# A change to a kernel

A Trainium2 kernel in raw Bass. Each change is traced through the code before it is run; then its result is given, and at the end why.

## The inputs

From the reference program:

~~~python
kernel_name = 'mk_cond_resid_d4_seqx_r2_62f061'
~~~

The reference program's inputs, by name, type and shape:

~~~text
x: float32 [2, 2048, 512]
cond_1024: float32 [2, 512]
L0_cond_Wx: float32 [512, 512]
L0_cond_Wh: float32 [512, 512]
L0_cond_b: float32 [512]
L2_cond_W_ih: float32 [512, 512]
L2_cond_W_hh: float32 [512, 512]
L2_cond_b_ih: float32 [512]
L2_cond_b_hh: float32 [512]
L3_cond_Wz: float32 [1024, 512]
L3_cond_bz: float32 [512]
L3_cond_Wr: float32 [1024, 512]
L3_cond_br: float32 [512]
L3_cond_Wh: float32 [1024, 512]
L3_cond_bh: float32 [512]
L3_cond_Wp: float32 [512, 512]
L3_cond_bp: float32 [512]
~~~

## The kernel

This version passes the check below.

~~~python
import concourse.bass as bass
from concourse import mybir
from contextlib import ExitStack
B, T, D = 2, 2048, 512
P = 128
QUAD = 32
NJ = P // QUAD
KT = D // P
STEPS = QUAD // B
ROWS = STEPS * B
CHUNKS = T // STEPS
PROP = 4
LAG = 2
GROUPS = STEPS // PROP
HALF = STEPS // 2
PARTS = 3
def cond_resid_kernel(nc, xT, condT, w_rnn_x, w_rnn_h, b_rnn, w_ih, w_hh, b_ih, b_hh,
                      w_rc_x, w_z_x, w_r_h, w_z_h, w_c_h, b_rcz, w_p, b_p, rnn_spill, gates_spill, out):
    fp32, bf16 = mybir.dt.float32, mybir.dt.bfloat16
    ALU = mybir.AluOpType
    ACT = mybir.ActivationFunctionType
    ctx = ExitStack()
    with ctx:
        def sb(name, *free, dtype=fp32):
            return ctx.enter_context(nc.sbuf_tensor(name, [P, *free], dtype))[:]
        def sem(name):
            return ctx.enter_context(nc.semaphore(name))
        rnn_x = sb("rnn_x", KT, D)
        rnn_h = sb("rnn_h", KT, NJ, P)
        rnn_h_parts = sb("rnn_h_parts", KT, NJ, PARTS, P, dtype=bf16)
        ih = sb("ih", KT, D)
        hh = sb("hh", KT, D)
        rc_x = sb("rc_x", KT, NJ, 2 * P)
        z_x = sb("z_x", KT, D)
        r_h = sb("r_h", KT, D)
        z_h = sb("z_h", KT, D)
        c_h = sb("c_h", KT, D)
        prop_w = sb("prop_w", KT, D)
        bias_ih = sb("bias_ih", KT)
        bias_hh = sb("bias_hh", KT)
        bias_rnn = sb("bias_rnn", P)
        bias_rcz = sb("bias_rcz", 3, P)
        bias_p = sb("bias_p", P)
        zeros = sb("zeros", QUAD)
        cond = sb("cond", KT, B)
        ones = sb("ones", QUAD)
        x_next = sb("x_next", KT, ROWS)
        x_mid = sb("x_mid", KT, ROWS)
        rnn_hist = sb("rnn_hist", KT, ROWS)
        rnn_rows = sb("rnn_rows", P)
        gates_rows = sb("gates_rows", 3, P)
        rnn_seeds = sb("rnn_seeds", STEPS, PARTS, P)
        gates_seeds = sb("gates_seeds", STEPS, 3, P)
        x1 = sb("x1", KT, ROWS)
        qx = sb("qx", KT, ROWS)
        qx_half = sb("qx_half", 2, ROWS)
        qx_sum = sb("qx_sum", ROWS)
        logit = sb("logit", ROWS)
        top = sb("top", STEPS)
        shifted = sb("shifted", ROWS)
        expd = sb("expd", ROWS)
        denom = sb("denom", STEPS)
        inv = sb("inv", STEPS)
        weight = sb("weight", ROWS)
        weight1 = sb("weight1", ROWS)
        x2 = sb("x2", KT, ROWS)
        mid_T = sb("mid_T", KT, ROWS)
        mid_pre = sb("mid_pre", KT, ROWS)
        mid_tanh = sb("mid_tanh", KT, ROWS)
        x3_new = sb("x3_new", KT, ROWS)
        x3 = sb("x3", KT, ROWS)
        y = sb("y", KT, ROWS)
        h_term = sb("h_term", KT, B)
        h_term_a = sb("h_term_a", KT, B)
        h_term_T = sb("h_term_T", KT, QUAD)
        l_parts = sb("l_parts", KT, PARTS, B, dtype=bf16)
        l_rest = sb("l_rest", KT, B)
        l_T = sb("l_T", PARTS * P)
        l_pre = sb("l_pre", KT, B)
        r_tanh, z_tanh = sb("r_tanh", KT, B), sb("z_tanh", KT, B)
        h_half = sb("h_half", KT, B)
        rh = sb("rh", KT, B)
        one_less_z = sb("one_less_z", KT, B)
        h_prop = sb("h_prop", KT, B)
        scan_mul = sb("scan_mul", KT, B, 2)
        scan_add = sb("scan_add", KT, B, 2)
        gru_hist = sb("gru_hist", STEPS, KT, B, 2)
        def bank(name):
            return ctx.enter_context(nc.psum_tensor(name, [P, 512], fp32))
        ps_r, ps_z, ps_c, ps_l, ps_p, ps_logit, ps_mid, ps_proj = (
            bank(n) for n in ("ps_r", "ps_z", "ps_c", "ps_l", "ps_p", "ps_logit", "ps_mid", "ps_proj"))
        r_T, z_T, c_T, p_T = (ps[:, P:2 * P].rearrange("p (k r) -> p k r", k=KT) for ps in (ps_r, ps_z, ps_c, ps_p))
        loaded_rnn, loaded_ih, loaded_gru = sem("loaded_rnn"), sem("loaded_ih"), sem("loaded_gru")
        x_next_loaded, x_mid_loaded, stored = sem("x_next_loaded"), sem("x_mid_loaded"), sem("stored")
        banks_clear, banks_open, ones_set, states_set = sem("banks_clear"), sem("banks_open"), sem("ones_set"), sem("states_set")
        h_term_product, h_term_T_done = sem("h_term_product"), sem("h_term_T_done")
        h_term_a_done, h_term_ready = sem("h_term_a_done"), sem("h_term_ready")
        l_seeded, l_product, l_T_done, l_pre_done, l_tanh_done = (
            sem(n) for n in ("l_seeded", "l_product", "l_T_done", "l_pre_done", "l_tanh_done"))
        l_high_done, l_rest_done, l_middle_done, l_ready = (sem(n) for n in ("l_high_done", "l_rest_done", "l_middle_done", "l_ready"))
        weight_parts = sem("weight_parts")
        r_seeded, r_product, r_T_done, r_tanh_done = (sem(n) for n in ("r_seeded", "r_product", "r_T_done", "r_tanh_done"))
        z_seeded, z_product, z_T_done, z_tanh_done = (sem(n) for n in ("z_seeded", "z_product", "z_T_done", "z_tanh_done"))
        c_seeded, c_product, c_T_done, c_tanh_done = (sem(n) for n in ("c_seeded", "c_product", "c_T_done", "c_tanh_done"))
        h_half_done, rh_ready, z_done, one_less_z_done, kept_done, h_ready = (
            sem(n) for n in ("h_half_done", "rh_ready", "z_done", "one_less_z_done", "kept_done", "h_ready"))
        p_seeded, p_product, p_T_done, p_ready = (sem(n) for n in ("p_seeded", "p_product", "p_T_done", "p_ready"))
        x1_done, qx_done, qx_half_done, qx_sum_done = (sem(n) for n in ("x1_done", "qx_done", "qx_half_done", "qx_sum_done"))
        logit_product, logit_done, top_done, shifted_done = (sem(n) for n in ("logit_product", "logit_done", "top_done", "shifted_done"))
        expd_done, denom_done, inv_done, weight_done = (sem(n) for n in ("expd_done", "denom_done", "inv_done", "weight_done"))
        weight1_done, x2_done, mid_product, mid_T_done = (sem(n) for n in ("weight1_done", "x2_done", "mid_product", "mid_T_done"))
        mid_pre_done, mid_tanh_done, x3_new_done, rc_in_product = (sem(n) for n in ("mid_pre_done", "mid_tanh_done", "x3_new_done", "rc_in_product"))
        rc_rows_done, z_in_product, z_rows_done = (sem(n) for n in ("rc_rows_done", "z_in_product", "z_rows_done"))
        rnn_in_product, rnn_rows_done = sem("rnn_in_product"), sem("rnn_rows_done")
        rnn_spilled, gates_spilled, seeds_clear = sem("rnn_spilled"), sem("gates_spilled"), sem("seeds_clear")
        rnn_fetched = [sem("rnn_fetched_0"), sem("rnn_fetched_1")]
        gates_fetched = [sem("gates_fetched_0"), sem("gates_fetched_1")]
        y_ready, x3_ready = sem("y_ready"), sem("x3_ready")
        def after(engine, semaphore, count):
            if not isinstance(count, int) or count > 0:
                engine.wait_ge(semaphore, count)
        def parts(i):
            if not isinstance(i, int):
                return True, True, True, True
            return i < CHUNKS, 1 <= i <= CHUNKS, LAG <= i, i + 2 < CHUNKS
        def next_rnn(i):
            return not isinstance(i, int) or i + 1 < CHUNKS
        def next_gru(i):
            return not isinstance(i, int) or LAG <= i + 1 < CHUNKS + LAG
        def last_step(i, u):
            return isinstance(i, int) and i == CHUNKS + LAG - 1 and u == STEPS - 1
        def all_iterations(engine, iteration):
            for i in range(LAG + 1):
                iteration(i)
            with engine.Fori(LAG + 1, CHUNKS - 2) as i:
                iteration(i)
            for i in range(CHUNKS - 2, CHUNKS + LAG):
                iteration(i)
        block = ctx.enter_context(nc.Block())
        @block.sync
        def _(sp):
            sp.dma_start(x_next[:, :, :], xT[0, :, :, :]).then_inc(x_next_loaded, 16)
            for tile, dram in ((rnn_x, w_rnn_x), (bias_rnn, b_rnn), (cond, condT), (rnn_h.rearrange("p k j n -> p k (j n)"), w_rnn_h)):
                sp.dma_start(tile, dram).then_inc(loaded_rnn, 16)
            sp.dma_start(x_mid[:, :, :], xT[0, :, :, :]).then_inc(x_mid_loaded, 16)
            for tile, dram in ((hh, w_hh), (bias_ih, b_ih), (bias_hh, b_hh), (ih, w_ih)):
                sp.dma_start(tile, dram).then_inc(loaded_ih, 16)
            def spill_rnn(chunk):
                sp.wait_ge(rnn_rows_done, chunk + 1)
                for half in range(2):
                    after(sp, rnn_fetched[half], 16 * B * chunk)
                sp.dma_start(rnn_spill, rnn_rows[:, :]).then_inc(rnn_spilled, 16)
            def fetch_rnn(chunk, half):
                steps = slice(HALF * half, HALF * (half + 1))
                sp.wait_ge(rnn_spilled, 16 * (chunk + 1))
                after(sp, l_seeded, STEPS * chunk - STEPS + HALF * (half + 1))
                for b in range(B):
                    sp.dma_start(rnn_seeds[b:P:QUAD, steps, 0, :], rnn_spill.rearrange("(j t b) n -> j t b n", j=NJ, b=B)[:, steps, b, :])\
                      .then_inc(rnn_fetched[half], 16)
            def fetch_gates(chunk, half):
                steps = slice(HALF * half, HALF * (half + 1))
                sp.wait_ge(gates_spilled, 16 * (chunk + 1))
                for seeded in (r_seeded, z_seeded, c_seeded):
                    after(sp, seeded, STEPS * chunk - STEPS + HALF * (half + 1))
                for b in range(B):
                    sp.dma_start(gates_seeds[b:P:QUAD, steps, :, :],
                                 gates_spill.rearrange("(j t b) g n -> j t b g n", j=NJ, b=B)[:, steps, b, :, :])\
                      .then_inc(gates_fetched[half], 16)
            sp.wait_ge(rnn_in_product, 1)
            sp.dma_start(x_next[:, :, :], xT[1, :, :, :]).then_inc(x_next_loaded, 16)
            sp.wait_ge(seeds_clear, 3)
            spill_rnn(0)
            fetch_rnn(0, 0)
            fetch_rnn(0, 1)
            for tile, dram in ((rc_x, w_rc_x), (z_x, w_z_x), (bias_rcz, b_rcz), (bias_p, b_p), (r_h, w_r_h), (z_h, w_z_h),
                               (c_h, w_c_h), (prop_w, w_p)):
                sp.dma_start(tile, dram).then_inc(loaded_gru, 16)
            def iteration(i):
                rnn, mid, gru, proj = parts(i)
                if proj:
                    sp.wait_ge(rnn_in_product, i + 2)
                    sp.dma_start(x_next[:, :, :], xT[i + 2, :, :, :]).then_inc(x_next_loaded, 16)
                if mid and (not isinstance(i, int) or i < CHUNKS):
                    sp.wait_ge(x1_done, i)
                    sp.dma_start(x_mid[:, :, :], xT[i, :, :, :]).then_inc(x_mid_loaded, 16)
                if next_rnn(i):
                    spill_rnn(i + 1)
                    fetch_rnn(i + 1, 0)
                if mid:
                    sp.wait_ge(rc_rows_done, i)
                    sp.wait_ge(z_rows_done, i)
                    for half in range(2):
                        after(sp, gates_fetched[half], 16 * B * (i - 1))
                    sp.dma_start(gates_spill, gates_rows[:, :, :]).then_inc(gates_spilled, 16)
                    fetch_gates(i - 1, 0)
                    fetch_gates(i - 1, 1)
                if next_rnn(i):
                    fetch_rnn(i + 1, 1)
                if gru:
                    sp.wait_ge(y_ready, i - LAG + 1)
                    sp.dma_start(out[i - LAG, :, :, :], y[:, :, :]).then_inc(stored, 16)
            all_iterations(sp, iteration)
            sp.wait_ge(stored, 16 * CHUNKS)
        @block.gpsimd
        def _(pool):
            tt = nc.gpsimd.tensor_tensor
            nc.gpsimd.memset(ones[:, :], 1.0).then_inc(ones_set, 1)
            nc.gpsimd.memset(rnn_seeds[:, :, :, :], 0.0).then_inc(seeds_clear, 1)
            nc.gpsimd.memset(gates_seeds[:, :, :, :], 0.0).then_inc(seeds_clear, 1)
            nc.gpsimd.memset(zeros[:, :], 0.0).then_inc(seeds_clear, 1)
            pool.wait_ge(loaded_rnn, 16 * 4)
            pool.wait_ge(loaded_ih, 16 * 4)
            pool.wait_ge(h_term_T_done, 1)
            tt(h_term_a[:, :, :], h_term_T[:, :, 0:B], bias_hh[:, :].unsqueeze(2).to_broadcast([P, KT, B]), ALU.add).then_inc(h_term_a_done, 1)
            pool.wait_ge(h_term_a_done, 1)
            tt(h_term[:, :, :], h_term_a[:, :, :], bias_ih[:, :].unsqueeze(2).to_broadcast([P, KT, B]), ALU.add).then_inc(h_term_ready, 1)
            pool.wait_ge(h_term_ready, 1)
            def by_time(tile):
                return tile.rearrange("p k (t b) -> p k t b", b=B)
            def iteration(i):
                rnn, mid, gru, proj = parts(i)
                if mid:
                    pool.wait_ge(l_tanh_done, STEPS * i)
                    pool.wait_ge(x_mid_loaded, 16 * i)
                    tt(x1[:, :, :], x_mid[:, :, :], rnn_hist[:, :, :], ALU.add).then_inc(x1_done, 1)
                    pool.wait_ge(x1_done, i)
                    for k in range(KT):
                        last = tt(qx[:, k, :].rearrange("p (t b) -> p t b", b=B), x1[:, k, :].rearrange("p (t b) -> p t b", b=B),
                                  cond[:, k, :].unsqueeze(1).to_broadcast([P, STEPS, B]), ALU.mult)
                    last.then_inc(qx_done, 1)
                    pool.wait_ge(qx_done, i)
                    tt(qx_half[:, :, :], qx[:, 0:2, :], qx[:, 2:4, :], ALU.add).then_inc(qx_half_done, 1)
                    pool.wait_ge(qx_half_done, i)
                    tt(qx_sum[:, :], qx_half[:, 0, :], qx_half[:, 1, :], ALU.add).then_inc(qx_sum_done, 1)
                    pool.wait_ge(top_done, i)
                    pair = logit[:, :].rearrange("p (t b) -> p t b", b=B)
                    tt(shifted[:, :].rearrange("p (t b) -> p t b", b=B), pair, top[:, :].unsqueeze(2).to_broadcast([P, STEPS, B]),
                       ALU.subtract).then_inc(shifted_done, 1)
                    pool.wait_ge(expd_done, i)
                    epair = expd[:, :].rearrange("p (t b) -> p t b", b=B)
                    tt(denom[:, :], epair[:, :, 0], epair[:, :, 1], ALU.add).then_inc(denom_done, 1)
                    pool.wait_ge(inv_done, i)
                    tt(weight[:, :].rearrange("p (t b) -> p t b", b=B), epair, inv[:, :].unsqueeze(2).to_broadcast([P, STEPS, B]),
                       ALU.mult).then_inc(weight_done, 1)
                    pool.wait_ge(weight_done, i)
                    tt(weight1[:, :], weight[:, :], ones[:, :], ALU.add).then_inc(weight1_done, 1)
                    pool.wait_ge(weight1_done, i)
                    tt(x2[:, :, :], x1[:, :, :], weight1[:, :].unsqueeze(1).to_broadcast([P, KT, ROWS]), ALU.mult).then_inc(x2_done, 1)
                    pool.wait_ge(mid_T_done, i)
                    for k in range(KT):
                        last = tt(mid_pre[:, k, :].rearrange("p (t b) -> p t b", b=B), mid_T[:, k, :].rearrange("p (t b) -> p t b", b=B),
                                  h_term[:, k, :].unsqueeze(1).to_broadcast([P, STEPS, B]), ALU.add)
                    last.then_inc(mid_pre_done, 1)
                    pool.wait_ge(mid_tanh_done, i)
                    tt(x3_new[:, :, :], x2[:, :, :], mid_tanh[:, :, :], ALU.add).then_inc(x3_new_done, 1)
                if gru:
                    pool.wait_ge(h_ready, STEPS * (i - LAG + 1))
                    after(pool, stored, 16 * (i - LAG))
                    for k in range(KT):
                        last = tt(y[:, k, :].rearrange("p (t b) -> p t b", b=B), x3[:, k, :].rearrange("p (t b) -> p t b", b=B),
                                  gru_hist[:, :, k, :, 1], ALU.add)
                    last.then_inc(y_ready, 1)
                    pool.wait_ge(y_ready, i - LAG + 1)
                if mid:
                    tt(x3[:, :, :], x2[:, :, :], mid_tanh[:, :, :], ALU.add).then_inc(x3_ready, 1)
                    pool.wait_ge(x3_ready, i)
            all_iterations(pool, iteration)
        @block.tensor
        def _(pe):
            def product(psum, rows, stationary, weights, width=P, tiles=range(KT)):
                for k in tiles:
                    for j in range(NJ):
                        last = nc.tensor.matmul(psum[QUAD * j:QUAD * j + rows, 0:width], stationary(k), weights(k, j),
                                                start=(k == 0), stop=(k == KT - 1))
                return last
            def seeded_product(psum, stationary, w):
                for k in range(KT):
                    for j in range(NJ):
                        last = nc.tensor.matmul(psum[QUAD * j:QUAD * j + B, 0:P], stationary(k), w[:, k, P * j:P * (j + 1)],
                                                start=False, stop=(k == KT - 1), skip_group_check=True)
                return last
            def rnn_product():
                for k in range(KT):
                    for j in range(NJ):
                        last = nc.tensor.matmul(ps_l[QUAD * j:QUAD * j + PARTS * B, 0:PARTS * P],
                                                l_parts[:, k, :, :].rearrange("p q b -> p (q b)"),
                                                rnn_h_parts[:, k, j, :, :].rearrange("p q n -> p (q n)"),
                                                start=False, stop=(k == KT - 1), skip_group_check=True)
                return last
            def open_bank(psum, width=P):
                for j in range(NJ):
                    last = nc.tensor.matmul(psum[QUAD * j:QUAD * (j + 1), 0:width], zeros[:, :], rnn_x[:, 0, 0:width], start=True, stop=True)
                return last
            def columns(w):
                return lambda k, j: w[:, k, P * j:P * (j + 1)]
            def project_rnn_input(chunk, tiles=range(KT)):
                if tiles[0] == 0:
                    pe.wait_ge(x_next_loaded, 16 * (chunk + 1))
                    after(pe, rnn_rows_done, chunk)
                last = product(ps_proj, ROWS, lambda k: x_next[:, k, :], columns(rnn_x), tiles=tiles)
                if tiles[-1] == KT - 1:
                    last.then_inc(rnn_in_product, 1)
            pe.wait_ge(banks_clear, 1)
            pe.wait_ge(loaded_rnn, 16 * 4)
            project_rnn_input(0)
            pe.wait_ge(seeds_clear, 3)
            open_bank(ps_l, PARTS * P).then_inc(banks_open, 1)
            for psum in (ps_p, ps_r, ps_z, ps_c):
                open_bank(psum).then_inc(banks_open, 1)
            project_rnn_input(1)
            pe.wait_ge(loaded_ih, 16 * 4)
            product(ps_mid, B, lambda k: cond[:, k, :], columns(hh)).then_inc(h_term_product, 1)
            pe.wait_ge(states_set, 2)
            pe.wait_ge(weight_parts, 2 * PARTS - 1)
            pe.wait_ge(ones_set, 1)
            MID = {3: (0, 1, 2), 4: (3,)}
            RC_IN = {7: (0, 1), 11: (2, 3)}
            Z_IN = {8: (0,), 9: (1,), 10: (2,), 12: (3,)}
            RNN_IN = {13: (0,), 14: (1,), 15: (2, 3)}
            def iteration(i):
                rnn, mid, gru, proj = parts(i)
                if isinstance(i, int) and i == 1:
                    pe.wait_ge(loaded_gru, 16 * 8)
                for u in range(STEPS):
                    t_rnn = STEPS * i + u
                    t_gru = STEPS * (i - LAG) + u
                    props = GROUPS * (i - LAG) + u // PROP
                    if gru:
                        if u % PROP == 0:
                            pe.wait_ge(p_ready, props)
                            state = lambda k: h_prop[:, k, :]
                        else:
                            pe.wait_ge(h_ready, t_gru)
                            state = lambda k: gru_hist[:, u - 1, k, :, 1]
                        pe.wait_ge(r_seeded, t_gru + 1)
                        seeded_product(ps_r, state, r_h).then_inc(r_product, 1)
                        pe.wait_ge(z_seeded, t_gru + 1)
                        seeded_product(ps_z, state, z_h).then_inc(z_product, 1)
                        pe.wait_ge(c_seeded, t_gru + 1)
                        pe.wait_ge(rh_ready, t_gru + 1)
                        seeded_product(ps_c, lambda k: rh[:, k, :], c_h).then_inc(c_product, 1)
                    if rnn:
                        after(pe, l_ready, t_rnn)
                        pe.wait_ge(l_seeded, t_rnn + 1)
                        rnn_product().then_inc(l_product, 1)
                    if mid and u == 1:
                        pe.wait_ge(qx_sum_done, i)
                        for j in range(NJ):
                            last = nc.tensor.matmul(ps_logit[QUAD * j:QUAD * (j + 1), 0:ROWS], ones[:, :], qx_sum[:, :], start=True, stop=True)
                        last.then_inc(logit_product, 1)
                    if u % PROP == PROP - 1:
                        if gru and not last_step(i, u):
                            pe.wait_ge(h_ready, t_gru + 1)
                            pe.wait_ge(p_seeded, props + 1)
                            seeded_product(ps_p, lambda k: gru_hist[:, u, k, :, 1], prop_w).then_inc(p_product, 1)
                    if mid and u in MID:
                        if 0 in MID[u]:
                            pe.wait_ge(x2_done, i)
                        last = product(ps_mid, ROWS, lambda k: x2[:, k, :], columns(ih), tiles=MID[u])
                        if KT - 1 in MID[u]:
                            last.then_inc(mid_product, 1)
                    if mid and u in RC_IN:
                        if 0 in RC_IN[u]:
                            pe.wait_ge(x3_new_done, i)
                        last = product(ps_mid, ROWS, lambda k: x3_new[:, k, :], lambda k, j: rc_x[:, k, j, :], 2 * P, RC_IN[u])
                        if KT - 1 in RC_IN[u]:
                            last.then_inc(rc_in_product, 1)
                    if mid and u in Z_IN:
                        if 0 in Z_IN[u]:
                            pe.wait_ge(rnn_rows_done, i + 2 if not isinstance(i, int) else min(i + 2, CHUNKS))
                        last = product(ps_proj, ROWS, lambda k: x3_new[:, k, :], columns(z_x), tiles=Z_IN[u])
                        if KT - 1 in Z_IN[u]:
                            last.then_inc(z_in_product, 1)
                    if proj and u in RNN_IN:
                        if 0 in RNN_IN[u] and mid:
                            pe.wait_ge(z_rows_done, i)
                        project_rnn_input(i + 2, RNN_IN[u])
            all_iterations(pe, iteration)
        @block.vector
        def _(dve):
            tt = nc.vector.tensor_tensor
            for psum in (ps_r, ps_z, ps_c, ps_l, ps_p, ps_logit, ps_mid, ps_proj):
                last = nc.vector.memset(psum[:, :], 0.0)
            last.then_inc(banks_clear, 1)
            nc.vector.memset(scan_mul[:, :, :, :], 0.0).then_inc(banks_clear, 1)
            dve.wait_ge(banks_clear, 2)
            def transposed(tile, psum):
                return nc.vector.transpose(tile, psum[:, 0:P])
            def flat(tile):
                return tile.rearrange("p k r -> p (k r)")
            def rnn_input_rows(chunk):
                dve.wait_ge(rnn_in_product, chunk + 1)
                after(dve, rnn_spilled, 16 * chunk)
                tt(rnn_rows[:, :], ps_proj[:, 0:P], bias_rnn[:, :], ALU.add).then_inc(rnn_rows_done, 1)
            dve.wait_ge(loaded_rnn, 16 * 4)
            rnn_input_rows(0)
            nc.vector.tensor_copy(h_prop[:, :, :], cond[:, :, :]).then_inc(states_set, 1)
            nc.vector.tensor_copy(l_parts[:, :, 0, :], cond[:, :, :]).then_inc(l_high_done, 1)
            dve.wait_ge(l_high_done, 1)
            tt(l_rest[:, :, :], cond[:, :, :], l_parts[:, :, 0, :], ALU.subtract).then_inc(l_rest_done, 1)
            dve.wait_ge(l_rest_done, 1)
            nc.vector.tensor_copy(l_parts[:, :, 1, :], l_rest[:, :, :]).then_inc(l_middle_done, 1)
            dve.wait_ge(l_middle_done, 1)
            tt(l_parts[:, :, 2, :], l_rest[:, :, :], l_parts[:, :, 1, :], ALU.subtract).then_inc(states_set, 1)
            for part in range(PARTS):
                nc.vector.tensor_copy(rnn_h_parts[:, :, :, part, :], rnn_h[:, :, :, :]).then_inc(weight_parts, 1)
                if part < PARTS - 1:
                    dve.wait_ge(weight_parts, 2 * part + 1)
                    tt(rnn_h[:, :, :, :], rnn_h[:, :, :, :], rnn_h_parts[:, :, :, part, :], ALU.subtract).then_inc(weight_parts, 1)
                    dve.wait_ge(weight_parts, 2 * part + 2)
            dve.wait_ge(h_term_product, 1)
            transposed(flat(h_term_T[:, :, :]), ps_mid).then_inc(h_term_T_done, 1)
            rnn_input_rows(1)
            dve.wait_ge(states_set, 2)
            def rnn_T(i, u):
                dve.wait_ge(l_product, STEPS * i + u + 1)
                nc.vector.transpose(l_T[:, :], ps_l[:, 0:PARTS * P]).then_inc(l_T_done, 1)
                dve.wait_ge(l_T_done, STEPS * i + u + 1)
                nc.vector.tensor_reduce(l_pre[:, :, :], l_T.rearrange("p (w k r) -> p k r w", w=PARTS, k=KT)[:, :, 0:PARTS * B, :]
                                        .rearrange("p k (q b) w -> p k b w q", b=B), mybir.AxisListType.XY, ALU.add).then_inc(l_pre_done, 1)
            def rnn_rest(i, u):
                t = STEPS * i + u + 2
                dve.wait_ge(l_tanh_done, t - 1)
                dve.wait_ge(l_high_done, t)
                tt(l_rest[:, :, :], rnn_hist[:, :, B * u:B * (u + 1)], l_parts[:, :, 0, :], ALU.subtract).then_inc(l_rest_done, 1)
            def rnn_middle(i, u):
                dve.wait_ge(l_rest_done, STEPS * i + u + 2)
                nc.vector.tensor_copy(l_parts[:, :, 1, :], l_rest[:, :, :]).then_inc(l_middle_done, 1)
            def rnn_low(i, u):
                dve.wait_ge(l_middle_done, STEPS * i + u + 2)
                tt(l_parts[:, :, 2, :], l_rest[:, :, :], l_parts[:, :, 1, :], ALU.subtract).then_inc(l_ready, 1)
            def iteration(i):
                rnn, mid, gru, proj = parts(i)
                for u in range(STEPS):
                    t = STEPS * (i - LAG) + u
                    props = GROUPS * (i - LAG) + u // PROP
                    if gru:
                        if u % PROP == 0:
                            after(dve, p_ready, props)
                            state = h_prop[:, :, :]
                        else:
                            dve.wait_ge(h_ready, t)
                            state = gru_hist[:, u - 1, :, :, 1]
                        nc.vector.tensor_scalar(h_half[:, :, :], state, 0.5, None, ALU.mult).then_inc(h_half_done, 1)
                    if rnn and u % PROP:
                        rnn_T(i, u - 1)
                        if not gru:
                            rnn_rest(i, u - 1)
                            rnn_middle(i, u - 1)
                            rnn_low(i, u - 1)
                    if mid and u == 5:
                        dve.wait_ge(mid_product, i)
                        transposed(flat(mid_T[:, :, :]), ps_mid).then_inc(mid_T_done, 1)
                    if mid and u == 12:
                        dve.wait_ge(rc_in_product, i)
                        if isinstance(i, int) and i == 1:
                            dve.wait_ge(loaded_gru, 16 * 8)
                        after(dve, gates_spilled, 16 * (i - 1))
                        tt(gates_rows[:, 0:2, :].rearrange("p g n -> p (g n)"), ps_mid[:, 0:2 * P],
                           bias_rcz[:, 0:2, :].rearrange("p g n -> p (g n)"), ALU.add).then_inc(rc_rows_done, 1)
                    if mid and u == 13:
                        dve.wait_ge(z_in_product, i)
                        tt(gates_rows[:, 2, :], ps_proj[:, 0:P], bias_rcz[:, 2, :], ALU.add).then_inc(z_rows_done, 1)
                    if mid and u == 2:
                        dve.wait_ge(logit_product, i)
                        nc.vector.tensor_scalar(logit[:, :], ps_logit[:, 0:ROWS], float(D) ** -0.5, None, ALU.mult).then_inc(logit_done, 1)
                        dve.wait_ge(logit_done, i)
                        pair = logit[:, :].rearrange("p (t b) -> p t b", b=B)
                        tt(top[:, :], pair[:, :, 0], pair[:, :, 1], ALU.max).then_inc(top_done, 1)
                    if mid and u == 3:
                        dve.wait_ge(denom_done, i)
                        nc.vector.reciprocal(inv[:, :], denom[:, :]).then_inc(inv_done, 1)
                    if gru:
                        if rnn and u % PROP:
                            rnn_rest(i, u - 1)
                        dve.wait_ge(r_product, t + 1)
                        transposed(ps_r[:, P:2 * P], ps_r).then_inc(r_T_done, 1)
                        if rnn and u % PROP:
                            rnn_middle(i, u - 1)
                        dve.wait_ge(h_half_done, t + 1)
                        dve.wait_ge(r_tanh_done, t + 1)
                        nc.vector.scalar_tensor_tensor(rh[:, :, :], r_tanh[:, :, :], 1.0, h_half[:, :, :], ALU.add, ALU.mult).then_inc(rh_ready, 1)
                        if rnn and u % PROP:
                            rnn_low(i, u - 1)
                        dve.wait_ge(z_product, t + 1)
                        transposed(ps_z[:, P:2 * P], ps_z).then_inc(z_T_done, 1)
                        dve.wait_ge(z_tanh_done, t + 1)
                        nc.vector.tensor_scalar(one_less_z[:, :, :], z_tanh[:, :, :], -0.5, 0.5, ALU.mult, ALU.add).then_inc(one_less_z_done, 1)
                        nc.vector.tensor_scalar(scan_mul[:, :, :, 1], z_tanh[:, :, :], 0.5, 0.5, ALU.mult, ALU.add).then_inc(z_done, 1)
                        dve.wait_ge(one_less_z_done, t + 1)
                        tt(scan_add[:, :, :, 1], one_less_z[:, :, :], state, ALU.mult).then_inc(kept_done, 1)
                        dve.wait_ge(c_product, t + 1)
                        transposed(ps_c[:, P:2 * P], ps_c).then_inc(c_T_done, 1)
                        dve.wait_ge(z_done, t + 1)
                        dve.wait_ge(kept_done, t + 1)
                        if u == 0:
                            after(dve, y_ready, i - LAG)
                        dve.wait_ge(c_tanh_done, t + 1)
                        nc.vector.tensor_tensor_scan(gru_hist[:, u, :, :, :].rearrange("p k b s -> p (k b s)"),
                                                     scan_mul[:, :, :, :].rearrange("p k b s -> p (k b s)"),
                                                     scan_add[:, :, :, :].rearrange("p k b s -> p (k b s)"),
                                                     0.0, ALU.mult, ALU.add).then_inc(h_ready, 1)
                    if u % PROP == PROP - 1:
                        if rnn:
                            rnn_T(i, u)
                        if gru and not last_step(i, u):
                            dve.wait_ge(p_product, props + 1)
                            transposed(ps_p[:, P:2 * P], ps_p).then_inc(p_T_done, 1)
                        if rnn:
                            rnn_rest(i, u)
                            rnn_middle(i, u)
                            rnn_low(i, u)
                        if proj and u == STEPS - 1:
                            rnn_input_rows(i + 2)
            all_iterations(dve, iteration)
        @block.scalar
        def _(act):
            def seed(psum, rows, width=P):
                return nc.scalar.activation(psum[:, 0:width], rows, ACT.Copy)
            def seed_rnn(i, u):
                if u % HALF == 0:
                    act.wait_ge(rnn_fetched[u // HALF], 16 * B * (i + 1))
                after(act, l_T_done, STEPS * i + u)
                seed(ps_l, rnn_seeds[:, u, :, :].rearrange("p q n -> p (q n)"), PARTS * P).then_inc(l_seeded, 1)
            def seed_gate(i, u, gate, psum, T_done, seeded):
                if u % HALF == 0:
                    act.wait_ge(gates_fetched[u // HALF], 16 * B * (i - LAG + 1))
                after(act, T_done, STEPS * (i - LAG) + u)
                seed(psum, gates_seeds[:, u, gate, :]).then_inc(seeded, 1)
            def seed_next_gate(i, u, gate, psum, T_done, seeded):
                if u < STEPS - 1:
                    seed_gate(i, u + 1, gate, psum, T_done, seeded)
                elif next_gru(i):
                    seed_gate(i + 1, 0, gate, psum, T_done, seeded)
            def rnn_tanh(i, u):
                act.wait_ge(l_pre_done, STEPS * i + u + 1)
                if u == 0 and not (isinstance(i, int) and i == 0):
                    act.wait_ge(x1_done, i)
                nc.scalar.activation(rnn_hist[:, :, B * u:B * (u + 1)], l_pre[:, :, :], ACT.Tanh).then_inc(l_tanh_done, 1)
                nc.scalar.activation(l_parts[:, :, 0, :], l_pre[:, :, :], ACT.Tanh).then_inc(l_high_done, 1)
                if u < STEPS - 1:
                    seed_rnn(i, u + 1)
                elif next_rnn(i):
                    seed_rnn(i + 1, 0)
            act.wait_ge(banks_open, 5)
            act.wait_ge(states_set, 2)
            seed_rnn(0, 0)
            def iteration(i):
                rnn, mid, gru, proj = parts(i)
                for u in range(STEPS):
                    t = STEPS * (i - LAG) + u
                    props = GROUPS * (i - LAG) + u // PROP
                    if rnn and u % PROP:
                        rnn_tanh(i, u - 1)
                    if mid and u == 6:
                        act.wait_ge(mid_pre_done, i)
                        nc.scalar.activation(mid_tanh[:, :, :], mid_pre[:, :, :], ACT.Tanh).then_inc(mid_tanh_done, 1)
                    if gru:
                        act.wait_ge(r_T_done, t + 1)
                        nc.scalar.activation(r_tanh[:, :, :], r_T[:, :, 0:B], ACT.Tanh, scale=0.5).then_inc(r_tanh_done, 1)
                        seed_next_gate(i, u, 0, ps_r, r_T_done, r_seeded)
                        act.wait_ge(z_T_done, t + 1)
                        nc.scalar.activation(z_tanh[:, :, :], z_T[:, :, 0:B], ACT.Tanh, scale=0.5).then_inc(z_tanh_done, 1)
                        seed_next_gate(i, u, 2, ps_z, z_T_done, z_seeded)
                        act.wait_ge(c_T_done, t + 1)
                        nc.scalar.activation(scan_add[:, :, :, 0], c_T[:, :, 0:B], ACT.Tanh).then_inc(c_tanh_done, 1)
                        seed_next_gate(i, u, 1, ps_c, c_T_done, c_seeded)
                    if mid and u == 2:
                        act.wait_ge(shifted_done, i)
                        nc.scalar.activation(expd[:, :], shifted[:, :], ACT.Exp).then_inc(expd_done, 1)
                    if u % PROP == PROP - 1:
                        if rnn:
                            rnn_tanh(i, u)
                        if gru and not last_step(i, u):
                            act.wait_ge(p_T_done, props + 1)
                            nc.scalar.activation(h_prop[:, :, :], p_T[:, :, 0:B], ACT.Tanh).then_inc(p_ready, 1)
                            seed(ps_p, bias_p[:, :]).then_inc(p_seeded, 1)
                if isinstance(i, int) and i == LAG - 1:
                    act.wait_ge(loaded_gru, 16 * 8)
                    seed(ps_p, bias_p[:, :]).then_inc(p_seeded, 1)
                    for gate, psum, T_done, seeded in ((0, ps_r, r_T_done, r_seeded), (2, ps_z, z_T_done, z_seeded),
                                                       (1, ps_c, c_T_done, c_seeded)):
                        seed_gate(i + 1, 0, gate, psum, T_done, seeded)
            all_iterations(act, iteration)
def kernel(**inputs):
    import numpy as np
    import concourse.bacc as bacc
    from concourse.bass_utils import run_bass_kernel_spmd
    a = {k: np.asarray(v) for k, v in inputs.items()}
    def by_feature(w):
        rest = w.shape[1:]
        w = w.reshape(NJ, KT, QUAD, *rest)
        return np.ascontiguousarray(np.swapaxes(w, 1, 2).reshape(P, KT, *rest))
    def by_row(b):
        return np.ascontiguousarray(np.repeat(b.reshape(NJ, P), QUAD, axis=0))
    Wr, Wz, Wh = a["L3_cond_Wr"], a["L3_cond_Wz"], a["L3_cond_Wh"]
    rc = np.stack([Wr[:D].reshape(D, NJ, P), Wh[:D].reshape(D, NJ, P)], axis=2).reshape(D, NJ, 2 * P)
    x = a["x"].reshape(B, CHUNKS, STEPS, NJ, KT, QUAD).transpose(1, 3, 5, 4, 2, 0)
    x = np.ascontiguousarray(x.reshape(CHUNKS, P, KT, ROWS))
    arrays = {
        "xT": x, "condT": by_feature(a["cond_1024"].T),
        "w_rnn_x": by_feature(a["L0_cond_Wx"]), "w_rnn_h": by_feature(a["L0_cond_Wh"]), "b_rnn": by_row(a["L0_cond_b"]),
        "w_ih": by_feature(a["L2_cond_W_ih"].T), "w_hh": by_feature(a["L2_cond_W_hh"].T),
        "b_ih": by_feature(a["L2_cond_b_ih"]), "b_hh": by_feature(a["L2_cond_b_hh"]),
        "w_rc_x": by_feature(rc), "w_z_x": by_feature(Wz[:D]),
        "w_r_h": by_feature(Wr[D:]), "w_z_h": by_feature(Wz[D:]), "w_c_h": by_feature(Wh[D:]),
        "b_rcz": np.stack([by_row(a["L3_cond_" + n]) for n in ("br", "bh", "bz")], axis=1),
        "w_p": by_feature(a["L3_cond_Wp"]), "b_p": by_row(a["L3_cond_bp"]),
    }
    nc = bacc.Bacc("TRN2", target_bir_lowering=False, num_devices=1)
    args = [nc.dram_tensor(name, v.shape, mybir.dt.from_np(v.dtype), kind="ExternalInput").ap() for name, v in arrays.items()]
    args.append(nc.dram_tensor("rnn_spill", (P, P), mybir.dt.float32, kind="Internal").ap())
    args.append(nc.dram_tensor("gates_spill", (P, 3, P), mybir.dt.float32, kind="Internal").ap())
    args.append(nc.dram_tensor("y_out", (CHUNKS, P, KT, ROWS), mybir.dt.float32, kind="ExternalOutput").ap())
    cond_resid_kernel(nc, *args)
    got = run_bass_kernel_spmd(nc, [arrays], core_ids=[0]).results[0]["y_out"]
    got = got.reshape(CHUNKS, NJ, QUAD, KT, STEPS, B).transpose(5, 0, 4, 1, 3, 2)
    return np.ascontiguousarray(got.reshape(B, T, D))
~~~

## The check

Each version is built for the chip and then run in the instruction-level simulator with its race detector on. The run must end, and the outputs must be finite and agree with the reference within bounds. A version can fail by a data race, a semaphore race, a deadlock, NaN or inf, wrong values, a read of memory that it has not written, or a refusal by the build. The simulator fills memory that was never written with NaN and refuses most reads of bytes that still belong to an earlier tile.

## Change 1, to the kernel above

~~~diff
--- before.py
+++ after.py
@@ -13,6 +13,7 @@
 LAG = 2
 GROUPS = STEPS // PROP
 HALF = STEPS // 2
+FRONT = 1
 PARTS = 3
 def cond_resid_kernel(nc, xT, condT, w_rnn_x, w_rnn_h, b_rnn, w_ih, w_hh, b_ih, b_hh,
                       w_rc_x, w_z_x, w_r_h, w_z_h, w_c_h, b_rcz, w_p, b_p, rnn_spill, gates_spill, out):
@@ -89,7 +90,10 @@
             return ctx.enter_context(nc.psum_tensor(name, [P, 512], fp32))
         ps_r, ps_z, ps_c, ps_l, ps_p, ps_logit, ps_mid, ps_proj = (
             bank(n) for n in ("ps_r", "ps_z", "ps_c", "ps_l", "ps_p", "ps_logit", "ps_mid", "ps_proj"))
-        r_T, z_T, c_T, p_T = (ps[:, P:2 * P].rearrange("p (k r) -> p k r", k=KT) for ps in (ps_r, ps_z, ps_c, ps_p))
+        z_T = ps_z[:, P:2 * P].rearrange("p (k r) -> p k r", k=KT)
+        r_T, c_T, p_T = ([bank[:, P:2 * P].rearrange("p (k r) -> p k r", k=KT)[:, k, :] for bank, k in
+                          ((front, slice(0, FRONT)), (others, slice(FRONT, KT)))]
+                         for front, others in ((ps_p, ps_r), (ps_p, ps_c), (ps_r, ps_p)))
         loaded_rnn, loaded_ih, loaded_gru = sem("loaded_rnn"), sem("loaded_ih"), sem("loaded_gru")
         x_next_loaded, x_mid_loaded, stored = sem("x_next_loaded"), sem("x_mid_loaded"), sem("stored")
         banks_clear, banks_open, ones_set, states_set = sem("banks_clear"), sem("banks_open"), sem("ones_set"), sem("states_set")
@@ -129,6 +133,8 @@
             return not isinstance(i, int) or LAG <= i + 1 < CHUNKS + LAG
         def last_step(i, u):
             return isinstance(i, int) and i == CHUNKS + LAG - 1 and u == STEPS - 1
+        def first_step(i, u):
+            return isinstance(i, int) and i == LAG and u == 0
         def all_iterations(engine, iteration):
             for i in range(LAG + 1):
                 iteration(i)
@@ -136,6 +142,7 @@
                 iteration(i)
             for i in range(CHUNKS - 2, CHUNKS + LAG):
                 iteration(i)
+        PIECES = [(slice(0, FRONT), slice(0, QUAD * FRONT)), (slice(FRONT, KT), slice(QUAD * FRONT, P))]
         block = ctx.enter_context(nc.Block())
         @block.sync
         def _(sp):
@@ -254,7 +261,7 @@
                     pool.wait_ge(mid_tanh_done, i)
                     tt(x3_new[:, :, :], x2[:, :, :], mid_tanh[:, :, :], ALU.add).then_inc(x3_new_done, 1)
                 if gru:
-                    pool.wait_ge(h_ready, STEPS * (i - LAG + 1))
+                    pool.wait_ge(h_ready, 2 * STEPS * (i - LAG + 1))
                     after(pool, stored, 16 * (i - LAG))
                     for k in range(KT):
                         last = tt(y[:, k, :].rearrange("p (t b) -> p t b", b=B), x3[:, k, :].rearrange("p (t b) -> p t b", b=B),
@@ -273,8 +280,10 @@
                         last = nc.tensor.matmul(psum[QUAD * j:QUAD * j + rows, 0:width], stationary(k), weights(k, j),
                                                 start=(k == 0), stop=(k == KT - 1))
                 return last
-            def seeded_product(psum, stationary, w):
+            def seeded_product(psum, stationary, w, ready=None, count=None):
                 for k in range(KT):
+                    if ready is not None and k in (0, FRONT):
+                        pe.wait_ge(ready, count if k == 0 else count + 1)
                     for j in range(NJ):
                         last = nc.tensor.matmul(psum[QUAD * j:QUAD * j + B, 0:P], stationary(k), w[:, k, P * j:P * (j + 1)],
                                                 start=False, stop=(k == KT - 1), skip_group_check=True)
@@ -327,18 +336,17 @@
                     props = GROUPS * (i - LAG) + u // PROP
                     if gru:
                         if u % PROP == 0:
-                            pe.wait_ge(p_ready, props)
+                            ready, count = (p_ready, 2 * props - 1) if not first_step(i, u) else (None, None)
                             state = lambda k: h_prop[:, k, :]
                         else:
-                            pe.wait_ge(h_ready, t_gru)
+                            ready, count = h_ready, 2 * t_gru - 1
                             state = lambda k: gru_hist[:, u - 1, k, :, 1]
                         pe.wait_ge(r_seeded, t_gru + 1)
-                        seeded_product(ps_r, state, r_h).then_inc(r_product, 1)
+                        seeded_product(ps_r, state, r_h, ready, count).then_inc(r_product, 1)
                         pe.wait_ge(z_seeded, t_gru + 1)
                         seeded_product(ps_z, state, z_h).then_inc(z_product, 1)
                         pe.wait_ge(c_seeded, t_gru + 1)
-                        pe.wait_ge(rh_ready, t_gru + 1)
-                        seeded_product(ps_c, lambda k: rh[:, k, :], c_h).then_inc(c_product, 1)
+                        seeded_product(ps_c, lambda k: rh[:, k, :], c_h, rh_ready, 2 * t_gru + 1).then_inc(c_product, 1)
                     if rnn:
                         after(pe, l_ready, t_rnn)
                         pe.wait_ge(l_seeded, t_rnn + 1)
@@ -350,9 +358,8 @@
                         last.then_inc(logit_product, 1)
                     if u % PROP == PROP - 1:
                         if gru and not last_step(i, u):
-                            pe.wait_ge(h_ready, t_gru + 1)
                             pe.wait_ge(p_seeded, props + 1)
-                            seeded_product(ps_p, lambda k: gru_hist[:, u, k, :, 1], prop_w).then_inc(p_product, 1)
+                            seeded_product(ps_p, lambda k: gru_hist[:, u, k, :, 1], prop_w, h_ready, 2 * t_gru + 1).then_inc(p_product, 1)
                     if mid and u in MID:
                         if 0 in MID[u]:
                             pe.wait_ge(x2_done, i)
@@ -386,6 +393,9 @@
             dve.wait_ge(banks_clear, 2)
             def transposed(tile, psum):
                 return nc.vector.transpose(tile, psum[:, 0:P])
+            def pieces_transposed(pieces, psum, T_done):
+                for (_, columns), piece in zip(PIECES, pieces):
+                    nc.vector.transpose(piece.rearrange("p k r -> p (k r)"), psum[:, columns]).then_inc(T_done, 1)
             def flat(tile):
                 return tile.rearrange("p k r -> p (k r)")
             def rnn_input_rows(chunk):
@@ -436,10 +446,10 @@
                     props = GROUPS * (i - LAG) + u // PROP
                     if gru:
                         if u % PROP == 0:
-                            after(dve, p_ready, props)
+                            after(dve, p_ready, 2 * props)
                             state = h_prop[:, :, :]
                         else:
-                            dve.wait_ge(h_ready, t)
+                            dve.wait_ge(h_ready, 2 * t)
                             state = gru_hist[:, u - 1, :, :, 1]
                         nc.vector.tensor_scalar(h_half[:, :, :], state, 0.5, None, ALU.mult).then_inc(h_half_done, 1)
                     if rnn and u % PROP:
@@ -471,15 +481,15 @@
                         dve.wait_ge(denom_done, i)
                         nc.vector.reciprocal(inv[:, :], denom[:, :]).then_inc(inv_done, 1)
                     if gru:
+                        dve.wait_ge(r_product, t + 1)
+                        pieces_transposed(r_T, ps_r, r_T_done)
                         if rnn and u % PROP:
                             rnn_rest(i, u - 1)
-                        dve.wait_ge(r_product, t + 1)
-                        transposed(ps_r[:, P:2 * P], ps_r).then_inc(r_T_done, 1)
-                        if rnn and u % PROP:
                             rnn_middle(i, u - 1)
                         dve.wait_ge(h_half_done, t + 1)
-                        dve.wait_ge(r_tanh_done, t + 1)
-                        nc.vector.scalar_tensor_tensor(rh[:, :, :], r_tanh[:, :, :], 1.0, h_half[:, :, :], ALU.add, ALU.mult).then_inc(rh_ready, 1)
+                        for n, (k, _) in enumerate(PIECES):
+                            dve.wait_ge(r_tanh_done, 2 * t + n + 1)
+                            nc.vector.scalar_tensor_tensor(rh[:, k, :], r_tanh[:, k, :], 1.0, h_half[:, k, :], ALU.add, ALU.mult).then_inc(rh_ready, 1)
                         if rnn and u % PROP:
                             rnn_low(i, u - 1)
                         dve.wait_ge(z_product, t + 1)
@@ -490,22 +500,23 @@
                         dve.wait_ge(one_less_z_done, t + 1)
                         tt(scan_add[:, :, :, 1], one_less_z[:, :, :], state, ALU.mult).then_inc(kept_done, 1)
                         dve.wait_ge(c_product, t + 1)
-                        transposed(ps_c[:, P:2 * P], ps_c).then_inc(c_T_done, 1)
+                        pieces_transposed(c_T, ps_c, c_T_done)
                         dve.wait_ge(z_done, t + 1)
                         dve.wait_ge(kept_done, t + 1)
                         if u == 0:
                             after(dve, y_ready, i - LAG)
-                        dve.wait_ge(c_tanh_done, t + 1)
-                        nc.vector.tensor_tensor_scan(gru_hist[:, u, :, :, :].rearrange("p k b s -> p (k b s)"),
-                                                     scan_mul[:, :, :, :].rearrange("p k b s -> p (k b s)"),
-                                                     scan_add[:, :, :, :].rearrange("p k b s -> p (k b s)"),
-                                                     0.0, ALU.mult, ALU.add).then_inc(h_ready, 1)
+                        for n, (k, _) in enumerate(PIECES):
+                            dve.wait_ge(c_tanh_done, 2 * t + n + 1)
+                            nc.vector.tensor_tensor_scan(gru_hist[:, u, k, :, :].rearrange("p k b s -> p (k b s)"),
+                                                         scan_mul[:, k, :, :].rearrange("p k b s -> p (k b s)"),
+                                                         scan_add[:, k, :, :].rearrange("p k b s -> p (k b s)"),
+                                                         0.0, ALU.mult, ALU.add).then_inc(h_ready, 1)
                     if u % PROP == PROP - 1:
                         if rnn:
                             rnn_T(i, u)
                         if gru and not last_step(i, u):
                             dve.wait_ge(p_product, props + 1)
-                            transposed(ps_p[:, P:2 * P], ps_p).then_inc(p_T_done, 1)
+                            pieces_transposed(p_T, ps_p, p_T_done)
                         if rnn:
                             rnn_rest(i, u)
                             rnn_middle(i, u)
@@ -525,7 +536,7 @@
             def seed_gate(i, u, gate, psum, T_done, seeded):
                 if u % HALF == 0:
                     act.wait_ge(gates_fetched[u // HALF], 16 * B * (i - LAG + 1))
-                after(act, T_done, STEPS * (i - LAG) + u)
+                after(act, T_done, (1 if gate == 2 else 2) * (STEPS * (i - LAG) + u))
                 seed(psum, gates_seeds[:, u, gate, :]).then_inc(seeded, 1)
             def seed_next_gate(i, u, gate, psum, T_done, seeded):
                 if u < STEPS - 1:
@@ -556,14 +567,16 @@
                         act.wait_ge(mid_pre_done, i)
                         nc.scalar.activation(mid_tanh[:, :, :], mid_pre[:, :, :], ACT.Tanh).then_inc(mid_tanh_done, 1)
                     if gru:
-                        act.wait_ge(r_T_done, t + 1)
-                        nc.scalar.activation(r_tanh[:, :, :], r_T[:, :, 0:B], ACT.Tanh, scale=0.5).then_inc(r_tanh_done, 1)
+                        for n, (k, _) in enumerate(PIECES):
+                            act.wait_ge(r_T_done, 2 * t + n + 1)
+                            nc.scalar.activation(r_tanh[:, k, :], r_T[n][:, :, 0:B], ACT.Tanh, scale=0.5).then_inc(r_tanh_done, 1)
                         seed_next_gate(i, u, 0, ps_r, r_T_done, r_seeded)
                         act.wait_ge(z_T_done, t + 1)
                         nc.scalar.activation(z_tanh[:, :, :], z_T[:, :, 0:B], ACT.Tanh, scale=0.5).then_inc(z_tanh_done, 1)
                         seed_next_gate(i, u, 2, ps_z, z_T_done, z_seeded)
-                        act.wait_ge(c_T_done, t + 1)
-                        nc.scalar.activation(scan_add[:, :, :, 0], c_T[:, :, 0:B], ACT.Tanh).then_inc(c_tanh_done, 1)
+                        for n, (k, _) in enumerate(PIECES):
+                            act.wait_ge(c_T_done, 2 * t + n + 1)
+                            nc.scalar.activation(scan_add[:, k, :, 0], c_T[n][:, :, 0:B], ACT.Tanh).then_inc(c_tanh_done, 1)
                         seed_next_gate(i, u, 1, ps_c, c_T_done, c_seeded)
                     if mid and u == 2:
                         act.wait_ge(shifted_done, i)
@@ -572,8 +585,9 @@
                         if rnn:
                             rnn_tanh(i, u)
                         if gru and not last_step(i, u):
-                            act.wait_ge(p_T_done, props + 1)
-                            nc.scalar.activation(h_prop[:, :, :], p_T[:, :, 0:B], ACT.Tanh).then_inc(p_ready, 1)
+                            for n, (k, _) in enumerate(PIECES):
+                                act.wait_ge(p_T_done, 2 * props + n + 1)
+                                nc.scalar.activation(h_prop[:, k, :], p_T[n][:, :, 0:B], ACT.Tanh).then_inc(p_ready, 1)
                             seed(ps_p, bias_p[:, :]).then_inc(p_seeded, 1)
                 if isinstance(i, int) and i == LAG - 1:
                     act.wait_ge(loaded_gru, 16 * 8)
~~~

### Trace

1. Hunks in order.
- `FRONT = 1`; `PIECES` = (k 0:1, columns 0:32) and (k 1:4, columns 32:128).
- `r_T`, `c_T`, `p_T` become two-piece lists. Front pieces of r and c lie in `ps_p[:, 128:160]`, the front of p in `ps_r[:, 128:160]`. The other pieces lie in columns 160:256 of their own bank. `z_T` is unchanged.
- `first_step` is true for i = 2, u = 0.
- Pool: the `h_ready` wait is doubled.
- PE: `seeded_product` waits `count` before k = 0 and `count + 1` before k = 1, on `p_ready`, `h_ready`, `rh_ready`.
- DVE: `pieces_transposed` issues two transposes, each incrementing `T_done`. `rh` and the scan are split. The r transposes move ahead of `rnn_rest`.
- ACT: the r, c and p tanh are split. The `seed_gate` wait is doubled for gates 0 and 1.

2. Counts. `r_T_done`, `r_tanh_done`, `rh_ready`, `c_T_done`, `c_tanh_done` and `h_ready` gain 2 per step. `p_T_done` and `p_ready` gain 2 per group.
- t = 0: PE takes `(None, None)`. DVE `after(dve, p_ready, 0)` is skipped. The c product waits `rh_ready` 1, then 2.
- t = 1: the r product waits `h_ready` 1, then 2, the two scans of step 0.
- t = 3: the p product waits `h_ready` 7, then 8. ACT waits `p_T_done` 1, 2 and brings `p_ready` to 2.
- t = 4 (props = 1): PE waits `p_ready` 1, then 2. DVE waits 2.
- Last step, t = 2047: waits 4095 and 4096. Pool at i = 129 waits 2·16·128 = 4096, which is reached.
- The z product follows the r product on PE, behind its `count + 1` wait, so all of `state` is ready.

Each semaphore is incremented by one engine only, and ScalarE and VectorE queues are strict FIFO per the Trainium skill, "PSUM — Partial Sum Buffer". The counts agree and no wait is unreachable.

3. Operands. `piece.rearrange("p k r -> p (k r)")` gives [128, 32] and [128, 96], against `psum[:, 0:32]` and `psum[:, 32:128]`. Both are whole 32×32 blocks in fp32 with one PSUM input. The scan slices `gru_hist[:, u, k, :, :]` hold 4 and 12 contiguous elements. `scan_mul[..., 0]` is zero from the memset, so each pair restarts and the split leaves the values unchanged. Every piece is written by its transpose before the tanh reads it.

4. Shared bytes `ps_p[:, 128:160]`.
- ACT reads the r front at step t; DVE then writes the c front. DVE passes `r_tanh_done >= 2t+2` before `rh` piece 1, earlier in its stream.
- ACT reads the c front; DVE writes the r front of step t+1. DVE waits `c_tanh_done` before the scans.
- The p front goes into `ps_r[:, 128:160]`, which nothing else in the loop uses now.

The bytes are ordered by those waits.

5. Banks within the r pieces. The same skill page says two engines on one bank × quadrant collide even at disjoint columns. DVE T0 reads `ps_r` and writes `ps_p`; T1 reads and writes `ps_r`. ACT piece 0 waits T0 and reads only `ps_p`, while T1 touches only `ps_r`. ACT piece 1 waits T1. `seed(ps_r)` waits `2 * (t+1)`, so both transposes are done. The c pieces have the same shape with `ps_c`. For p, T0 reads `ps_p` and writes `ps_r`, ACT piece 0 reads `ps_r`, and T1 stays in `ps_p`. These pairs are disjoint.

6. Does the p front write into `ps_r` meet another engine? At u = 3, ACT last touched `ps_r` in `seed_next_gate(... ps_r ...)` of step 3. ACT then ran the z tanh and c tanh, and DVE waited on `c_tanh_done` 8, so the seed is behind by queue order. PE's r product of step 4 waits `p_ready >= 1`, which fires on completion of ACT piece 0, the read of `ps_r`. ACT piece 1 reads `ps_p` meanwhile. Closed by `p_ready`.

7. Does PE's p product meet the c front in `ps_p`? It waits `h_ready >= 2t+1`. Scan 0 follows `c_tanh_done >= 2t+1`, the completion of ACT's read of the c front. Closed.

8. Does the r front write into `ps_p` at the first step of a group meet ACT's `seed(ps_p, bias_p)`? At u = 3 ACT issues: p tanh 0 (`p_ready` 1), p tanh 1 (`p_ready` 2), then the seed writing `ps_p[:, 0:128]` (`p_seeded` 2). At step 4 DVE waits `p_ready >= 2`, then `r_product >= 5`, then T0 writes `ps_p[:, 128:160]` on all 128 partitions.
- `r_product` 5 depends on `r_seeded >= 5`, incremented by ACT in step 3 before the p tanh, and on `p_ready >= 2`. Neither follows the seed.
- `p_seeded` is awaited only by PE at u = 7.
- DVE's other waits before T0 at u = 4: `rnn_T` is skipped since `u % PROP` is 0, and no mid block runs at u = 4. At u = 12 `rc_in_product` comes from PE at u = 11 and carries nothing later from ACT.
- `rnn_tanh(i, 3)` precedes the p tanh on ACT, so `l_tanh_done` does not cover the seed.

No semaphore orders ACT's write of bank `ps_p` against DVE's write of that bank. The columns are disjoint and the bank and quadrants are the same.

9. Before the change, DVE touched `ps_p` only after `p_product`, which followed `p_seeded`. The gap is therefore new. The first group differs: the seed at i = 1 precedes the `seed_gate` calls on ACT, so `r_seeded >= 1` covers it by queue order. The first unordered pair is at i = 2, between u = 3 and u = 4, and it recurs every group.

In time, the seed starts straight after p tanh 1. DVE T0 needs the remaining 12 matmuls of the r product (k = 1..3, four j each) after `p_ready` 2. The seed probably ends first on a typical schedule. The ordering is by duration only, with no wait behind it.

10. Remaining places.
- `rh` pieces are rewritten at step t+1 after DVE's `c_product >= t+1` wait.
- `h_prop` piece 0 is rewritten after `p_T_done`, behind `p_product`, which follows all earlier matmuls that read it, since matmuls complete in program order. DVE's reads of it come before its p transposes.
- `r_tanh` is rewritten after `r_T_done` of the next step, behind DVE's `rh` ops.
- `scan_add[:, k, :, 0]` piece 1 is written by ACT while scan 0 reads only k = 0, on disjoint bytes.
- `rnn_rest` and `rnn_middle` keep their `l_tanh_done`, `l_high_done` and `l_rest_done` waits.
- DVE writes change no written-bits, so the seeded accumulation is unaffected.

11. Weighing. Counts, shapes and byte-level orderings hold, so a deadlock, a refusal and wrong values are not expected. One fault stands: the seed of `ps_p` and the r front transpose use one bank × quadrant from two engines with nothing between them. A detector that goes by semaphore order per bank would report it at t = 4. One that needs shared bytes or real overlap in time may let it through. The forecast is a PSUM bank conflict, with a pass as the real alternative.

Verdict before the run: it fails with a data race (chance of passing: 36 in 100).

### Result

The version failed with a data race.

~~~text
PsumBankConflict: PSUM bank conflict (core 0): DVE WRITE(ps_p) and the earlier Activation WRITE(ps_p) both use PSUM bank 4, partitions 0-31, and nothing orders them: the earlier instruction is Activation instruction #151 and engine DVE is only synchronized with Activation instructions through #150.
Prior Instruction I-12959 : ACT Activation out=[dt.float32@ps_p_set:[[512, 128], [1, 128]]] in=[dt.float32@bias_p_set:[[128, 128], [1, 128]], 0, 1, 0] func=ActivationFunctionType.Copy  update:S[p_seeded]++1
Current Instruction I-9297 : DVE StreamTranspose wait:S[r_product]>=5 out=[dt.float32@ps_p_set+128:[[512, 128], [1, 32]]] in=[dt.float32@ps_r_set:[[512, 128], [1, 32]]]  update:S[r_T_done]++1
~~~

## Trying a fix

Step 8 of the trace found this fault. Instruction #151 is `seed(ps_p, bias_p[:, :])` with `p_seeded`; DVE is synchronized through #150, p tanh 1. The r front transpose, waiting `r_product` >= 5, is step t = 4. It needs a wait on `p_seeded` for `props + 1`.

~~~diff
--- before.py
+++ after.py
@@ -483,4 +483,6 @@
                     if gru:
                         dve.wait_ge(r_product, t + 1)
+                        if u % PROP == 0:
+                            dve.wait_ge(p_seeded, props + 1)
                         pieces_transposed(r_T, ps_r, r_T_done)
                         if rnn and u % PROP:
~~~

`p_seeded` is 1 before the first group and gains one per group, so `props + 1` names exactly the seed before the transpose: 2 at t = 4. ACT issues that seed without waiting on the new step, so no cycle arises, and the next increment follows DVE's p transposes. The c fronts come later in DVE's stream and are covered. The other shared-bank pairs close on paper. The remaining risk is a second conflict that this one hid. Chance of passing: 88 in 100.

The patched version passed the check.

The run confirms that the wait orders the seed before the r front transpose, and no second conflict shows; the patched version was not run on a chip. The patch cures the fault. It gives up only the overlap of that seed with the r transposes at a group's first step. "gains one per group" leaves out the last group: `last_step` skips its seed, and no later step waits for it. The code shows no other place to mend.

## Why change 1 failed

The deciding rule comes from the Trainium skill, "PSUM — Partial Sum Buffer": two engines on one bank × quadrant collide even at disjoint columns. In the original kernel VectorE's in-loop accesses to `ps_p` followed `p_product`, which PE raised after its own wait on `p_seeded`.

A chip is exposed too: if the two writes overlap in time, that page gives `PSUM_COLLISION` and mostly dropped writes. Whether they overlap on hardware is not run.

The trace in hindsight. The forecast was right, and steps 8 and 9 decided it.

Step 9's "DVE touched `ps_p` only after `p_product`" is false as worded: the opening `nc.vector.memset(psum[:, :], 0.0)` also writes it, ordered by `banks_clear` and `banks_open`.

Step 11's doubt rested on a guess about the detector. The message settles it: missing semaphore order per bank and quadrant is enough. Step 9's timing estimate is not run. The trace named no second fault, and the patched version showed none. Step 2's "Each semaphore is incremented by one engine only" holds for the semaphores counted there but not for every one in the kernel: `l_high_done` is raised once by VectorE and afterwards by ScalarE. Its "`p_T_done` and `p_ready` gain 2 per group" leaves out the last group, whose p transposes and p tanh `last_step` skips.

To carry over. When a change parks a result in spare columns of another PSUM bank, list every access by any other engine to that bank in the quadrants that the result uses, reseeding writes included. For each one, find the waits that put it wholly before or wholly after the new access. They may reach it through a later instruction of the same engine or through a third engine, but a wait on the instruction just before it does not cover it.
